# A change to a kernel

A Trainium2 kernel in raw Bass. Each change is traced through the code before it is run; then its result is given, and at the end why.

## The inputs

From the reference program:

~~~python
kernel_name = 'mk_audio_tower_d1_tok_audfeat256_r4_925321'
~~~

The reference program's inputs, by name, type and shape:

~~~text
x: float32 [128, 64, 750]
L0_tok_w: float32 [1, 64]
L0_tok_b: float32 [1]
L0_attn_w_qkv: float32 [192, 64]
L0_attn_b_qkv: float32 [192]
L0_attn_w_proj: float32 [64, 64]
L0_attn_b_proj: float32 [64]
L0_attn_scale: float32 []
L0_attn_riem_scale: float32 []
L0_attn_grassman_scale: float32 []
L0_attn_bn_gamma: float32 [24]
L0_attn_bn_beta: float32 [24]
L0_attn_bn_mean: float32 [24]
L0_attn_bn_var: float32 [24]
L0_attn_conv_w: float32 [8, 24]
L0_attn_conv_b: float32 [8]
L0_ffn_route_id: int32 [64]
L0_ffn_Wi: float32 [128, 64]
L0_ffn_bi: float32 [128]
L0_ffn_Wr: float32 [2, 16, 128, 128]
L0_ffn_br: float32 [2, 16, 128]
L0_ffn_Ws: float32 [2, 1, 128, 128]
L0_ffn_bs: float32 [2, 1, 128]
L0_ffn_Wo: float32 [64, 128]
L0_ffn_bo: float32 [64]
~~~

## The kernel

This version passes the check below. Parts that the changes do not touch are left out, as marked.

~~~python
from contextlib import ExitStack
import numpy as np
import concourse.bass as bass
import concourse.mybir as mybir
F32 = mybir.dt.float32
BF16 = mybir.dt.bfloat16
I32 = mybir.dt.int32
ALU = mybir.AluOpType
ACT = mybir.ActivationFunctionType
AX = mybir.AxisListType
B, C, T = 128, 64, 750
WIN = 8
N = (T + WIN - 1) // WIN
NP = 96
TP = N * WIN
H, D = 8, 8
PAIRS = B // 2
NT, NTAU = 6, 12
HID, EXP, LAYERS = 128, 16, 2
GP = 16
NG = PAIRS // GP
CP = 4
NCH = PAIRS // CP
HALF = TP // 2
LN_EPS = 1e-5
# ... lines 26 to 32 stand in the diff
        pool_step = ctx.enter_context(sem("pool_step"))
        dve_step = ctx.enter_context(sem("dve_step"))
        act_step = ctx.enter_context(sem("act_step"))
        pe_step = ctx.enter_context(sem("pe_step"))
        upper = ctx.enter_context(nc.sbuf_tensor("upper", [128, 1], F32))
        mask4 = ctx.enter_context(nc.sbuf_tensor("mask4", [128, 4], F32))
# ... lines 39 to 43 left out
        w_in = ctx.enter_context(nc.sbuf_tensor("w_in", [128, 6, 64], F32))
        wr_in = ctx.enter_context(nc.sbuf_tensor("wr_in", [128, 34, 128], F32))
        wi_in = ctx.enter_context(nc.sbuf_tensor("wi_in", [128, 64], F32))
# ... lines 47 to 51 left out
        ps_t = ctx.enter_context(nc.psum_tensor("ps_t", [128, 4, 512], F32))
# ... lines 53 to 56 left out
        def _(sp):
            def load(dst, src):
                sp.dma_start(dst, src).then_inc(param_in, 16)
# ... lines 60 to 96 left out
            sp.wait_ge(param_in, 16 * len(LOADS))
        n_loads = len(LOADS)
        @block.gpsimd
        def _(pool):
            done = 0
            def step(ins):
                nonlocal done
                done += 1
                ins.then_inc(pool_step, 1)
                pool.wait_ge(pool_step, done)
# ... lines 107 to 122 left out
                                    pattern=[[-8, 16]], channel_multiplier=1))
            step(pool.affine_select(out=m, in_=m, compare_op=ALU.is_ge, fill=0.0, base=7,
                                    pattern=[[8, 16]], channel_multiplier=-1))
            diagonal(k["delta_q"][:], 0, [[-8, 16], [-1, 8]], 1)
            for part in range(3):
                diagonal(k["pair_sel"][32 * part:32 * part + 32], 0, [[-2, GP], [-1, 2], [0, 64]], 1)
# ... lines 129 to 134 stand in the diff
        @block.vector
        def _(dve):
            done = 0
            def step(ins):
                nonlocal done
                done += 1
                ins.then_inc(dve_step, 1)
                dve.wait_ge(dve_step, done)
# ... lines 143 to 166 left out
            step(dve.tensor_scalar(k["score_w"][:], k["score_w"][:], tokw[:, 0:1], None, ALU.mult))
# ... lines 168 to 181 left out
                    step(dve.tensor_copy(k["w_bd"][q, s, q], ps_t[q, 0, s * 128 + 64 * b:s * 128 + 64 * b + 64]))
# ... lines 183 to 188 left out
                step(dve.tensor_copy(k["wi_bd"][q, b, :], ps_t[q, 1, 0:128]))
            step(dve.tensor_copy(k["wo_t"][:], ps_t[:, 1, 128:192]))
            step(dve.tensor_copy(k["ffn_bias"][:, 0:35], ps_t[:, 1, 192:227]))
            for l in range(LAYERS):
                dve.wait_ge(pe_step, 3)
                step(dve.tensor_tensor(shared_t[:, l, :], ps_t[:, 2, l * 128:l * 128 + 128], k["ident"][:], ALU.add))
# ... lines 195 to 215 left out
        def _(pe):
            pe.wait_ge(param_in, 16 * n_loads)
            pe.wait_ge(pool_step, marks["pool"])
            for s in range(4):
                mm = pe.transpose(ps_t[0:64, 0, s * 128:s * 128 + 128], w_in[:, s, :], k["ident"][:])
            mm = pe.transpose(ps_t[0:64, 1, 0:128], wi_in[:, :], k["ident"][:])
            for s in range(4):
                mm = pe.matmul(ps_t[64:128, 0, s * 128:s * 128 + 128], w_in[:, s, :], k["ident"][:], start=True, stop=True)
            mm.then_inc(pe_step, 1)
            pe.matmul(ps_t[64:128, 1, 0:128], wi_in[:, :], k["ident"][:], start=True, stop=True)
            pe.transpose(ps_t[:, 1, 128:192], wo_in[:, :], k["ident"][0:64, 0:64])
            pe.transpose(ps_t[:, 1, 192:227], bias_in[0:35, :], k["ident"][0:35, 0:35]).then_inc(pe_step, 1)
            for l in range(LAYERS):
                mm = pe.transpose(ps_t[:, 2, l * 128:l * 128 + 128], wr_in[:, 32 + l, :], k["ident"][:])
            mm.then_inc(pe_step, 1)
            for n in range(8):
                if n == 0:
                    pe.wait_ge(dve_step, marks["weights out"])
                if n >= 2:
                    pe.wait_ge(dve_step, marks["shared out"] + 4 * (n - 1))
# ... lines 236 to 246 stand in the diff
        scores_out = ctx.enter_context(sem("scores_out"))
        shifted = ctx.enter_context(sem("shifted"))
        exps = ctx.enter_context(sem("exps"))
        dve_step = ctx.enter_context(sem("dve_step"))
# ... lines 251 to 258 stand in the diff
        parts = ctx.enter_context(nc.sbuf_tensor("parts", [96, TP], BF16))
        prod = ctx.enter_context(nc.sbuf_tensor("prod", [128, 2, TP], F32))
# ... lines 261 to 300 stand in the diff
                act.activation(soft[:].rearrange("p w k -> p (w k)").rearrange("p (a t) -> p a t", a=2),
                               ps_score[:, :, 0:HALF], ACT.Identity, bias=k["tok_bias"][:, 0:1]).then_inc(scores_out, 1)
                act.wait_ge(shifted, g + 1)
# ... lines 304 to 358 stand in the diff
        pads = ctx.enter_context(sem("pads"))
        mean_done = ctx.enter_context(sem("mean_done"))
        centered = ctx.enter_context(sem("centered"))
        squared = ctx.enter_context(sem("squared"))
        var_done = ctx.enter_context(sem("var_done"))
        std_done = ctx.enter_context(sem("std_done"))
        rstd_done = ctx.enter_context(sem("rstd_done"))
        xn_done = ctx.enter_context(sem("xn_done"))
        qk_done = ctx.enter_context(sem("qk_done"))
        qk_out = ctx.enter_context(sem("qk_out"))
        tok_done = ctx.enter_context(sem("tok_done"))
        tok_out = ctx.enter_context(sem("tok_out"))
        gram_done = ctx.enter_context(sem("gram_done"))
        gram_out = ctx.enter_context(sem("gram_out"))
        stored = [ctx.enter_context(sem(f"stored{a}")) for a in range(2)]
        xc = ctx.enter_context(nc.sbuf_tensor("xc", [128, 2, CP, NP], F32))
        sq = ctx.enter_context(nc.sbuf_tensor("sq_ln", [128, 2, CP, NP], F32))
        rstd = ctx.enter_context(nc.sbuf_tensor("rstd", [128, 2, CP, NP], F32))
        xn = ctx.enter_context(nc.sbuf_tensor("xn", [128, 2, CP, NP], F32))
        tok = ctx.enter_context(nc.sbuf_tensor("tok", [96, 2, CP, 2, 192], F32))
        ps_mean = ctx.enter_context(nc.psum_tensor("ps_mean", [128, 512], F32))
        ps_var = ctx.enter_context(nc.psum_tensor("ps_var", [128, 512], F32))
        ps_qk = ctx.enter_context(nc.psum_tensor("ps_qk", [128, 2, 512], F32))
        ps_tok = ctx.enter_context(nc.psum_tensor("ps_tok", [96, 2, 512], F32))
        ps_gram = ctx.enter_context(nc.psum_tensor("ps_gram", [128, 512], F32))
        block = ctx.enter_context(nc.Block())
        W = CP * NP
        def flat(view):
            return view.rearrange("p r m -> p (r m)")
        @block.sync
        def _(sp):
            def store(c, a):
                sp.wait_ge(tok_out, CP * (c + 1))
                sp.dma_start(v_dram[bass.ds(c * 2 * CP, 2 * CP)].rearrange("b m f -> m b f"),
                             tok[:, a].rearrange("p r b f -> p (r b) f")[:, :, 128:192]).then_inc(stored[a], 16)
                sp.dma_start(top_dram[bass.ds(c * 2 * CP, 2 * CP)].rearrange("b m f -> m b f"),
                             tok[0:8, a].rearrange("p r b f -> p (r b) f")[:, :, 0:128]).then_inc(stored[a], 16)
            with sp.Fori(0, (NCH) // 2) as twice:
                c = twice * 2
                store(c, 0)
                store(c + 1, 1)
            for a in range(2):
# ... lines 401 to 473 stand in the diff
    with ExitStack() as ctx:
        top_in = ctx.enter_context(sem("top_in"))
        aug_zero = ctx.enter_context(sem("aug_zero"))
        turned = ctx.enter_context(sem("turned"))
        dve_step = ctx.enter_context(sem("dve_step"))
        roots = ctx.enter_context(sem("roots"))
        m_turned = ctx.enter_context(sem("m_turned"))
        aug = ctx.enter_context(nc.sbuf_tensor("aug", [128, KH, D, 2 * D], F32))
        top = ctx.enter_context(nc.sbuf_tensor("top", [128, D, KH, D], F32))
        rows = ctx.enter_context(nc.sbuf_tensor("head_rows", [128, KH, D, D], F32))
# ... lines 484 to 493 left out
        ps_turn = ctx.enter_context(nc.psum_tensor("ps_turn", [128, 8, 512], F32))
# ... lines 495 to 497 left out
        def _(sp):
            sp.dma_start(top[:].rearrange("p n k d -> p (n k d)"), top_dram.rearrange("b m f -> b (m f)")).then_inc(top_in, 16)
# ... lines 500 to 506 left out
        def _(act):
            act.wait_ge(dve_step, DIAG_STEP)
            act.activation(rs[:], diag[:], ACT.Sqrt).then_inc(roots, 1)
        @block.vector
        def _(dve):
            done = 0
            def step(ins):
                nonlocal done
                done += 1
                ins.then_inc(dve_step, 1)
                dve.wait_ge(dve_step, done)
# ... lines 518 to 594 left out
def attend(nc, q_cm, k_cm, m_t, o_cm, v_dram, k):
    sem = nc.semaphore
    N2 = 2 * N
    with ExitStack() as ctx:
# ... lines 599 to 611 left out
        sq = sb("sq", [128, 6, 2 * N2])
# ... lines 613 to 619 left out
        ps_dot = ctx.enter_context(nc.psum_tensor("ps_dot", [128, 2, 512], F32))
        ps_a = ctx.enter_context(nc.psum_tensor("ps_a", [128, 3, 512], F32))
        ps_x = ctx.enter_context(nc.psum_tensor("ps_x", [128, 512], F32))
        ps_b = ctx.enter_context(nc.psum_tensor("ps_b", [128, 512], F32))
        ps_o = ctx.enter_context(nc.psum_tensor("ps_o", [128, 512], F32))
# ... lines 625 to 713 left out
            def step(i, a, has_prev, has_next):
                prev = i - 1
                pe.wait_ge(s["q_ready"], i + 1)
                pe.wait_ge(s["keys_ready"], 3 * (i + 1))
                pe.wait_ge(s["turned_ready"], i + 1)
                for g in range(6):
                    j, mi = divmod(g, 2)
                    if has_prev or g >= 2:
                        pe.wait_ge(s["squared"], 6 * i + g - 1)
                    for t in (2 * j, 2 * j + 1):
                        mm = pe.matmul(ps_dot[:, g % 2, N2 * (t % 2):N2 * (t % 2) + N2],
                                       k_blk[:, a, mi * NT + t].rearrange("p k h m -> p (k h m)"), q_z[:, a, :], start=True, stop=True)
                    mm.then_inc(s["dots_done"], 1)
                    if has_prev and g == 0:
                        soft(prev, 1 - a, 0)
                    if has_prev and g == 2:
                        soft(prev, 1 - a, 1)
                    if has_next and g == 3:
                        turn_keys(i + 1, 1 - a)
                if has_prev:
                    pe.wait_ge(s["sub_done"], prev + 1)
                for j in range(3):
                    for t in (2 * j, 2 * j + 1):
                        mm = pe.matmul(ps_a[:, j, N2 * (t % 2):N2 * (t % 2) + N2], k_mix[:, a, t].rearrange("p q o m -> p (q o m)"),
                                       q_z[:, a, :], start=(t % 2 == 0), stop=False, skip_group_check=True)
                    if j == 2:
                        mm.then_inc(s["keys_used"], 1)
                    for mi in range(2):
                        pe.wait_ge(s["squared"], 6 * i + 2 * j + mi + 1)
                        mm = pe.matmul(ps_a[64 * mi:64 * mi + 64, j, 0:2 * N2], k["mix_w"][:], sq[:, 2 * j + mi, :],
                                       start=False, stop=True, skip_group_check=True)
                mm.then_inc(s["mixed"], 1)
                if has_prev:
                    soft(prev, 1 - a, 2)
# ... lines 748 to 766 left out
            def step(i, a, has_prev, has_next):
                for g in range(6):
                    if has_prev and g == 0:
                        act.wait_ge(s["mixed"], i)
                    act.wait_ge(s["dots_done"], 6 * i + g + 1)
                    act.activation(sq[:, g, :], ps_dot[:, g % 2, 0:2 * N2], ACT.Square).then_inc(s["squared"], 1)
                    if has_prev and g == 2:
                        shift_out(i - 1)
                    if has_next and g == 3:
                        turned_out(i + 1, 1 - a)
                if has_prev:
                    exps(i - 1)
# ... lines 779 to 783 left out
        def _(dve):
# ... lines 785 to 802 left out
            def output(i):
# ... lines 804 to 806 left out
                dve.tensor_tensor(o_cm[:, span(i, 1), 0:N].rearrange("p i n -> p (i n)"), ps_o[:, 0:N], inv[:], ALU.mult).then_inc(s["out_done"], 1)
            def shifted(prev, first=False):
                dve.wait_ge(s["max_out"], prev + 1)
                dve.wait_ge(s["av_done"], prev)
                dve.tensor_tensor(prob[:].rearrange("p (j t) n -> p j t n", t=2), ps_a[:, :, 0:2 * N2].rearrange("p j (t n) -> p j t n", t=2),
                                  shift[:].unsqueeze(1).unsqueeze(1).broadcast_to([128, 3, 2, N2]), ALU.subtract).then_inc(s["sub_done"], 1)
            def sums_of(prev):
                dve.wait_ge(s["exp_done"], prev + 1)
                dve.tensor_reduce(sums[:, 0, :], prob[:, 0:4, :].rearrange("p t n -> p n t"), AX.X, ALU.add)
                dve.tensor_tensor(sums[:, 1, :], prob[:, 4, :], prob[:, 5, :], ALU.add).then_inc(s["sum_done"], 1)
            def step(i, a, has_prev, has_next):
                if has_prev:
                    maxima(i - 1)
                if has_next:
                    queries(i + 1, 1 - a)
                if has_prev:
                    shifted(i - 1)
                    if has_prev == "two":
                        output(i - 2)
                    sums_of(i - 1)
# ... lines 827 to 842 left out
def feed_forward(nc, tokens, o_cm, out, k):
    sem = nc.semaphore
    with ExitStack() as ctx:
# ... lines 846 to 848 left out
        stored = [ctx.enter_context(sem(f"out_stored{a}")) for a in range(2)]
        def sb(name, shape):
            return ctx.enter_context(nc.sbuf_tensor(name, shape, F32))
        h1 = sb("h1", [128, 2, CP, N])
        xc = sb("f_xc", [128, 2, CP, N])
        sq = sb("f_sq", [128, 2, CP, N])
        rstd = sb("f_rstd", [128, 2, CP, N])
        xn = sb("f_xn", [128, 2, CP, N])
        hid = sb("hid", [128, 3, CP, 2, N])
        w_sel = sb("w_sel", [128, 2, CP, LAYERS, HID + 1])
        rows = sb("rows", [N, 2, CP, 2 * C])
        ps = ctx.enter_context(nc.psum_tensor("ps_f", [128, 8, 512], F32))
        block = ctx.enter_context(nc.Block())
        W = CP * N
        def flat(view):
            return view.rearrange("p r m -> p (r m)")
        @block.sync
        def _(sp):
            def store(c, a):
                sp.wait_ge(s["row_out"], CP * (c + 1))
                sp.dma_start(out[span(c, 2 * CP)].rearrange("b n f -> n b f"),
                             rows[:, a].rearrange("n r (b f) -> n (r b) f", b=2)).then_inc(stored[a], 16)
            with sp.Fori(0, (NCH) // 2) as twice:
                c = twice * 2
                store(c, 0)
                store(c + 1, 1)
            for a in range(2):
                sp.wait_ge(stored[a], 16 * NCH // 2)
        @block.gpsimd
        def _(pool):
            def select(c, a):
                if not (isinstance(c, int) and c < 2):
                    pool.wait_ge(s["lay_out"], 2 * CP * (c - 1))
                for r in range(CP):
                    e = pool.value_load(k["route"][0:1, span(c * CP + r, 1)], min_val=0, max_val=EXP)
                    pool.tensor_copy(w_sel[:, a, r].rearrange("p l f -> p (l f)"),
                                     k["ffn_w"][:, bass.ds(e, 1)].rearrange("p e l f -> p (e l f)")).then_inc(s["sel_done"], 1)
            select(0, 0)
            select(1, 1)
            with pool.Fori(1, (NCH) // 2) as twice:
                c = twice * 2
                select(c, 0)
# ... lines 891 to 976 stand in the diff
            return ctx.enter_context(nc.sbuf_tensor(name, shape, dt))
        k = {
            "ident": sb("ident", [128, 128]), "ident_g": sb("ident_g", [128, 4, 128]),
            "score_w": sb("score_w", [128, GP, 32]), "pair_sel": sb("pair_sel", [96, GP, 128], BF16),
            "mean_w": sb("mean_w", [128, 128]), "w_bd": sb("w_bd", [128, 4, 128]), "w_tok": sb("w_tok", [128, 2, 192]),
            "wi_bd": sb("wi_bd", [128, 2, HID]), "wo_t": sb("wo_t", [128, C]), "mask16": sb("mask16", [128, 16]),
            "delta_q": sb("delta_q", [128, 16, 8]), "delta": sb("delta", [128, 8]), "hmask": sb("hmask", [128, 8]),
            "conv1": sb("conv1", [128, 8]), "mix_w": sb("mix_w", [128, 64]), "conv_const": sb("conv_const", [128, 1]),
            "vmask": sb("vmask", [128, NT, H]), "den_w": sb("den_w", [128, 2, 64]), "tok_bias": sb("tok_bias", [32, 1]),
            "qkv_bias": sb("qkv_bias", [128, 3]), "proj_bias": sb("proj_bias", [128, 1]), "ln_eps": sb("ln_eps", [128, 1]),
            "bias_row": sb("bias_row", [96, 2, 192]), "bo_row": sb("bo_row", [N, 2, C]),
            "ffn_w": sb("ffn_w", [128, EXP + 1, LAYERS, HID + 1]), "ffn_bias": sb("ffn_bias", [128, 35]),
            "route_in": sb("route_in", [1, PAIRS], I32), "route": sb("route", [1, PAIRS], I32),
        }
# ... lines 991 to 998 stand in the diff
                project(nc, tokens, q_cm, k_cm, gram, v_dram, top_dram, k)
                orthogonalise(nc, gram, m_t, top_dram, k)
            attend(nc, q_cm, k_cm, m_t, q_cm, v_dram, k)
            feed_forward(nc, tokens, q_cm, out, k)
_PARAMS = {
    "tok_w": "L0_tok_w", "tok_b": "L0_tok_b", "w_qkv": "L0_attn_w_qkv", "b_qkv": "L0_attn_b_qkv", "w_proj": "L0_attn_w_proj",
# ... lines 1005 to 1029 left out
~~~

## The check

Each version is built for the chip and then run in the instruction-level simulator with its race detector on. The run must end, and the outputs must be finite and agree with the reference within bounds. A version can fail by a data race, a semaphore race, a deadlock, NaN or inf, wrong values, a read of memory that it has not written, or a refusal by the build. The simulator fills memory that was never written with NaN and refuses most reads of bytes that still belong to an earlier tile.

## Change 1, to the kernel above

~~~diff
--- before.py
+++ after.py
@@ -26,7 +26,7 @@
 BN_EPS = 1e-5
 def raw(ap, offset, pattern):
     return bass.AP(ap.tensor, offset, pattern)
-def constants(nc, sb, p, k):
+def constants(nc, p, x_g, x_in, k):
     sem = nc.semaphore
     with ExitStack() as ctx:
         param_in = ctx.enter_context(sem("param_in"))
@@ -129,6 +129,8 @@
             marks["pool"] = done
         @block.scalar
         def _(act):
+            for g in range(2):
+                load_group(act, p["x"], x_g, x_in, g, g)
             act.wait_ge(dve_step, 2)
             act.activation(bn_rows[:, 3, :], bn_rows[:, 3, :], ACT.Sqrt).then_inc(act_step, 1)
             act.activation(bn_col[:, :, 1], bn_col[:, :, 1], ACT.Sqrt).then_inc(act_step, 1)
@@ -236,11 +238,16 @@
                 for q in range(4):
                     mm = pe.transpose(ps_t[:, 3 if n % 2 else 0, q * 128:q * 128 + 128], wr_in[:, 4 * n + q, :], k["ident"][:])
                 mm.then_inc(pe_step, 1)
-def pool_windows(nc, x, tokens, k):
+GROUP_LOADS = GP // 4
+def load_group(eng, x, x_g, x_in, g, a):
+    rows = x.rearrange("b f t -> (b f) t").rearrange("(n p) t -> p n t", p=128)
+    for q in range(GROUP_LOADS):
+        at = g * GP + 4 * q
+        eng.dma_start(x_g[:, a, 4 * q:4 * q + 4, 0:T],
+                      rows[:, slice(at, at + 4) if isinstance(g, int) else bass.ds(at, 4), :]).then_inc(x_in[a], 16)
+def pool_windows(nc, x, x_g, x_in, tokens, k):
     sem = nc.semaphore
-    rows = x.rearrange("b f t -> (b f) t").rearrange("(n p) t -> p n t", p=128)
     with ExitStack() as ctx:
-        x_in = [ctx.enter_context(sem(f"x_in{a}")) for a in range(2)]
         x_used = ctx.enter_context(sem("x_used"))
         pad_zero = ctx.enter_context(sem("pad_zero"))
         scores_done = ctx.enter_context(sem("scores_done"))
@@ -251,8 +258,6 @@
         weights_done = ctx.enter_context(sem("weights_done"))
         spread_done = ctx.enter_context(sem("spread_done"))
         spread_used = ctx.enter_context(sem("spread_used"))
-        prod_done = ctx.enter_context(sem("prod_done"))
-        x_g = ctx.enter_context(nc.sbuf_tensor("x_g", [128, 2, GP, TP], F32))
         soft = ctx.enter_context(nc.sbuf_tensor("soft", [32, N, WIN], F32))
         rest = ctx.enter_context(nc.sbuf_tensor("rest", [32, TP], F32))
         stat = ctx.enter_context(nc.sbuf_tensor("stat", [32, 2, N], F32))
@@ -261,40 +266,48 @@
         ps_score = ctx.enter_context(nc.psum_tensor("ps_score", [32, 2, 512], F32))
         ps_spread = ctx.enter_context(nc.psum_tensor("ps_spread", [128, 4, 512], F32))
         block = ctx.enter_context(nc.Block())
-        LOADS_G = GP // 4
         @block.sync
         def _(sp):
-            with sp.Fori(0, (NG) // 2) as twice:
-                g = twice * 2
+            with sp.Fori(1, NG // 2) as n:
                 for a in range(2):
-                    sp.wait_ge(x_used, (g + a + 1) * 1)
-                    for q in range(LOADS_G):
-                        sp.dma_start(x_g[:, a, 4 * q:4 * q + 4, 0:T],
-                                     rows[:, bass.ds((g + a) * GP + 4 * q, 4), :]).then_inc(x_in[a], 16)
+                    sp.wait_ge(x_used, 2 * n + a - 1)
+                    load_group(sp, x, x_g, x_in, 2 * n + a, a)
+        def groups(eng, group):
+            with eng.Fori(0, NG // 2 - 1) as n:
+                group(2 * n, 0, n, True)
+                group(2 * n + 1, 1, n, True)
+            group(NG - 2, 0, NG // 2 - 1, True)
+            group(NG - 1, 1, NG // 2 - 1, False)
         @block.tensor
         def _(pe):
-            with pe.Fori(0, (NG) // 2) as twice:
-                g = twice * 2
-                for a in range(2):
-                    pe.wait_ge(x_in[a], (twice + 1) * 16 * LOADS_G)
-                    pe.wait_ge(pad_zero, 1)
-                    pe.wait_ge(scores_out, g + a + 1)
+            def score(a, n):
+                for half in range(2):
+                    mm = pe.matmul(ps_score[:, half, 0:HALF], k["score_w"][:, n, :], x_g[:, a, n, half * HALF:half * HALF + HALF],
+                                   start=(n == 0), stop=(n == GP - 1))
+                return mm
+            def group(g, a, twin, has_next):
+                if has_next:
+                    pe.wait_ge(x_in[1 - a], (twin + (1 if a else 0) + 1) * 16 * GROUP_LOADS)
+                    pe.wait_ge(scores_out, g + 1)
+                pe.wait_ge(weights_done, g + 1)
+                for n in range(GP):
+                    pe.wait_ge(spread_used, g * GP + n + 1)
                     for half in range(2):
-                        for n in range(GP):
-                            mm = pe.matmul(ps_score[:, half, 0:HALF], k["score_w"][:, n, :],
-                                           x_g[:, a, n, half * HALF:half * HALF + HALF],
-                                           start=(n == 0), stop=(n == GP - 1))
+                        mm = pe.matmul(ps_spread[:, 2 * (n % 2) + half, 0:HALF], k["pair_sel"][:, n, :],
+                                       parts[:, half * HALF:half * HALF + HALF], start=True, stop=True)
+                    mm.then_inc(spread_done, 1)
+                    if has_next:
+                        mm = score(1 - a, n)
+                if has_next:
                     mm.then_inc(scores_done, 1)
-                    pe.wait_ge(weights_done, g + a + 1)
-                    for n in range(GP):
-                        pe.wait_ge(spread_used, (g + a) * GP + n + 1)
-                        for half in range(2):
-                            mm = pe.matmul(ps_spread[:, 2 * (n % 2) + half, 0:HALF], k["pair_sel"][:, n, :],
-                                           parts[:, half * HALF:half * HALF + HALF], start=True, stop=True)
-                        mm.then_inc(spread_done, 1)
+            pe.wait_ge(x_in[0], 16 * GROUP_LOADS)
+            pe.wait_ge(pad_zero, 1)
+            for n in range(GP):
+                mm = score(0, n)
+            mm.then_inc(scores_done, 1)
+            groups(pe, group)
         @block.scalar
         def _(act):
-            act.sem_inc(scores_out, 1)
             with act.Fori(0, NG) as g:
                 act.wait_ge(scores_done, g + 1)
                 act.wait_ge(weights_done, g)
@@ -304,55 +317,61 @@
                 act.activation(soft[:], soft[:], ACT.Exp).then_inc(exps, 1)
         @block.vector
         def _(dve):
+            def softmax(i):
+                def step(n, ins):
+                    ins.then_inc(dve_step, 1)
+                    dve.wait_ge(dve_step, i * 8 + n)
+                def over(view):
+                    return view.unsqueeze(2).broadcast_to([32, N, WIN])
+                dve.wait_ge(scores_out, i + 1)
+                step(1, dve.tensor_reduce(stat[:, 0, :], soft[:], AX.X, ALU.max))
+                dve.tensor_tensor(soft[:], soft[:], over(stat[:, 0, :]), ALU.subtract).then_inc(shifted, 1)
+                dve.wait_ge(exps, i + 1)
+                step(2, dve.tensor_reduce(stat[:, 0, :], soft[:], AX.X, ALU.add))
+                step(3, dve.reciprocal(stat[:, 1, :], stat[:, 0, :]))
+                step(4, dve.tensor_tensor(soft[:], soft[:], over(stat[:, 1, :]), ALU.mult))
+                flat = soft[:].rearrange("p w k -> p (w k)")
+                dve.wait_ge(spread_done, i * GP)
+                step(5, dve.tensor_copy(parts[0:32, :], flat))
+                step(6, dve.tensor_tensor(rest[:], flat, parts[0:32, :], ALU.subtract))
+                step(7, dve.tensor_copy(parts[32:64, :], rest[:]))
+                step(8, dve.tensor_tensor(flat, rest[:], parts[32:64, :], ALU.subtract))
+                dve.tensor_copy(parts[64:96, :], flat).then_inc(weights_done, 1)
+            def group(g, a, twin, has_next):
+                for n in range(GP):
+                    dve.wait_ge(spread_done, g * GP + n + 1)
+                    dve.tensor_tensor(prod[:, n % 2, :].rearrange("p (a t) -> p a t", a=2),
+                                      x_g[:, a, n, :].rearrange("p (a t) -> p a t", a=2),
+                                      ps_spread[:, 2 * (n % 2):2 * (n % 2) + 2, 0:HALF], ALU.mult).then_inc(spread_used, 1)
+                    dve.wait_ge(spread_used, g * GP + n + 3)
+                    at = slice(g * GP + n, g * GP + n + 1) if isinstance(g, int) else bass.ds(g * GP + n, 1)
+                    dve.tensor_reduce(tokens[:, at, 0:N], prod[:, n % 2, :].rearrange("p (w k) -> p w k", k=WIN), AX.X, ALU.add)
+                dve.sem_inc(x_used, 1)
+                if has_next:
+                    softmax(g + 1)
             dve.memset(x_g[:, :, :, T:TP], 0.0).then_inc(pad_zero, 1)
-            dve.sem_inc(x_used, 2)
             dve.sem_inc(spread_used, 2)
-            with dve.Fori(0, (NG) // 2) as twice:
-                g = twice * 2
-                for a in range(2):
-                    i = g + a
-                    def step(n, ins):
-                        ins.then_inc(dve_step, 1)
-                        dve.wait_ge(dve_step, i * 8 + n)
-                    def over(view):
-                        return view.unsqueeze(2).broadcast_to([32, N, WIN])
-                    dve.wait_ge(scores_out, i + 2)
-                    step(1, dve.tensor_reduce(stat[:, 0, :], soft[:], AX.X, ALU.max))
-                    dve.tensor_tensor(soft[:], soft[:], over(stat[:, 0, :]), ALU.subtract).then_inc(shifted, 1)
-                    dve.wait_ge(exps, i + 1)
-                    step(2, dve.tensor_reduce(stat[:, 0, :], soft[:], AX.X, ALU.add))
-                    step(3, dve.reciprocal(stat[:, 1, :], stat[:, 0, :]))
-                    dve.wait_ge(spread_done, i * GP)
-                    step(4, dve.tensor_tensor(soft[:], soft[:], over(stat[:, 1, :]), ALU.mult))
-                    flat = soft[:].rearrange("p w k -> p (w k)")
-                    step(5, dve.tensor_copy(parts[0:32, :], flat))
-                    step(6, dve.tensor_tensor(rest[:], flat, parts[0:32, :], ALU.subtract))
-                    step(7, dve.tensor_copy(parts[32:64, :], rest[:]))
-                    step(8, dve.tensor_tensor(flat, rest[:], parts[32:64, :], ALU.subtract))
-                    dve.tensor_copy(parts[64:96, :], flat).then_inc(weights_done, 1)
-                    for n in range(GP):
-                        dve.wait_ge(spread_done, i * GP + n + 1)
-                        ins = dve.tensor_tensor(prod[:, n % 2, :].rearrange("p (a t) -> p a t", a=2),
-                                                x_g[:, a, n, :].rearrange("p (a t) -> p a t", a=2),
-                                                ps_spread[:, 2 * (n % 2):2 * (n % 2) + 2, 0:HALF], ALU.mult)
-                        ins.then_inc(spread_used, 1)
-                        dve.wait_ge(spread_used, i * GP + n + 3)
-                        ins = dve.tensor_reduce(tokens[:, bass.ds(i * GP + n, 1), 0:N],
-                                                prod[:, n % 2, :].rearrange("p (w k) -> p w k", k=WIN), AX.X, ALU.add)
-                        ins.then_inc(prod_done, 1)
-                    ins = dve.sem_inc(x_used, 1)
+            softmax(0)
+            groups(dve, group)
 def span(c, n):
     return slice(c * n, c * n + n) if isinstance(c, int) else bass.ds(c * n, n)
-def two_stages(eng, count, first, second):
-    first(0, 0, 0)
+def two_stages(eng, count, first, second, order):
+    def both(c, a, n):
+        for stage, part in order:
+            if stage:
+                second(part, c, a, n)
+            else:
+                first(part, c + 1, 1 - a, n + a)
+    def alone(stage, which, c, a, n):
+        for s, part in order:
+            if s == which:
+                stage(part, c, a, n)
+    alone(first, 0, 0, 0, 0)
     with eng.Fori(0, count // 2 - 1) as n:
-        first(2 * n + 1, 1, n)
-        second(2 * n, 0, n)
-        first(2 * n + 2, 0, n + 1)
-        second(2 * n + 1, 1, n)
-    first(count - 1, 1, count // 2 - 1)
-    second(count - 2, 0, count // 2 - 1)
-    second(count - 1, 1, count // 2 - 1)
+        both(2 * n, 0, n)
+        both(2 * n + 1, 1, n)
+    both(count - 2, 0, count // 2 - 1)
+    alone(second, 1, count - 1, 1, count // 2 - 1)
 def project(nc, tokens, q_cm, k_cm, gram, v_dram, top_dram, k):
     sem = nc.semaphore
     with ExitStack() as ctx:
@@ -401,73 +420,82 @@
                 sp.wait_ge(stored[a], 32 * NCH // 2)
         @block.tensor
         def _(pe):
-            def norm(c, a, n):
-                pe.wait_ge(pads, c + 1)
-                pe.wait_ge(centered, c)
-                pe.matmul(ps_mean[:, 0:W], k["mean_w"][:], tokens[:, span(c, CP), :], start=True, stop=True).then_inc(mean_done, 1)
-                pe.wait_ge(squared, c + 1)
-                pe.wait_ge(std_done, c)
-                pe.matmul(ps_var[:, 0:W], k["mean_w"][:], flat(sq[:, a]), start=True, stop=True).then_inc(var_done, 1)
-            def products(c, a, n):
-                pe.wait_ge(xn_done, c + 1)
-                pe.wait_ge(qk_out, 2 * c)
-                for s in range(2):
-                    pe.matmul(ps_qk[:, s, 0:W], k["w_bd"][:, s, :], flat(xn[:, a]), start=True, stop=True).then_inc(qk_done, 1)
-                for r in range(CP):
+            def norm(part, c, a, n):
+                if part == 0:
+                    pe.wait_ge(pads, c + 1)
+                    pe.wait_ge(centered, c)
+                    pe.matmul(ps_mean[:, 0:W], k["mean_w"][:], tokens[:, span(c, CP), :], start=True, stop=True).then_inc(mean_done, 1)
+                if part == 1:
+                    pe.wait_ge(squared, c + 1)
+                    pe.wait_ge(std_done, c)
+                    pe.matmul(ps_var[:, 0:W], k["mean_w"][:], flat(sq[:, a]), start=True, stop=True).then_inc(var_done, 1)
+            def products(part, c, a, n):
+                if part == 0:
+                    pe.wait_ge(xn_done, c + 1)
+                    pe.wait_ge(qk_out, 2 * c)
+                    for s in range(2):
+                        pe.matmul(ps_qk[:, s, 0:W], k["w_bd"][:, s, :], flat(xn[:, a]), start=True, stop=True).then_inc(qk_done, 1)
+                for r in ((0, 1), (2, 3))[part]:
                     pe.wait_ge(tok_out, CP * c + max(r - 1, 0))
                     pe.matmul(ps_tok[:, r % 2, 0:384], xn[:, a, r, :], k["w_tok"][:].rearrange("p b f -> p (b f)"),
                               start=True, stop=True).then_inc(tok_done, 1)
-                pe.wait_ge(gram_out, c)
-                pe.wait_ge(tok_out, CP * (c + 1))
-                for r in range(CP):
-                    for b in range(2):
-                        for j in range(4):
-                            rows = tok[0:N, a, r, b, 32 * j:32 * j + 32]
-                            mm = pe.matmul(ps_gram[32 * j:32 * j + 32, 64 * r + 32 * b:64 * r + 32 * b + 32], rows, rows,
-                                           start=True, stop=True)
-                mm.then_inc(gram_done, 1)
-            two_stages(pe, NCH, norm, products)
+                if part == 1:
+                    pe.wait_ge(gram_out, c)
+                    pe.wait_ge(tok_out, CP * (c + 1))
+                    for r in range(CP):
+                        for b in range(2):
+                            for j in range(4):
+                                rows = tok[0:N, a, r, b, 32 * j:32 * j + 32]
+                                mm = pe.matmul(ps_gram[32 * j:32 * j + 32, 64 * r + 32 * b:64 * r + 32 * b + 32], rows, rows,
+                                               start=True, stop=True)
+                    mm.then_inc(gram_done, 1)
+            two_stages(pe, NCH, norm, products, [(0, 0), (1, 0), (0, 1), (1, 1)])
         @block.scalar
         def _(act):
-            def norm(c, a, n):
-                act.wait_ge(centered, c + 1)
-                act.wait_ge(var_done, c)
-                act.activation(sq[:, a], xc[:, a], ACT.Square).then_inc(squared, 1)
-                act.wait_ge(var_done, c + 1)
-                act.wait_ge(xn_done, c)
-                act.activation(flat(rstd[:, a]), ps_var[:, 0:W], ACT.Sqrt, bias=k["ln_eps"][:, 0:1]).then_inc(std_done, 1)
-            def products(c, a, n):
-                at = span(c, CP)
-                for s, out in enumerate((q_cm, k_cm)):
-                    act.wait_ge(qk_done, 2 * c + s + 1)
-                    act.activation(out[:, at, :], ps_qk[:, s, 0:W].rearrange("p (r m) -> p r m", r=CP), ACT.Identity,
-                                   bias=k["qkv_bias"][:, s:s + 1]).then_inc(qk_out, 1)
-                at = span(c, 2 * CP)
-                act.wait_ge(gram_done, c + 1)
-                act.activation(gram[:, at, :], ps_gram[:, 0:256].rearrange("p (b e) -> p b e", e=32), ACT.Copy).then_inc(gram_out, 1)
-            two_stages(act, NCH, norm, products)
+            def norm(part, c, a, n):
+                if part == 0:
+                    act.wait_ge(centered, c + 1)
+                    act.wait_ge(var_done, c)
+                    act.activation(sq[:, a], xc[:, a], ACT.Square).then_inc(squared, 1)
+                if part == 1:
+                    act.wait_ge(var_done, c + 1)
+                    act.wait_ge(xn_done, c)
+                    act.activation(flat(rstd[:, a]), ps_var[:, 0:W], ACT.Sqrt, bias=k["ln_eps"][:, 0:1]).then_inc(std_done, 1)
+            def products(part, c, a, n):
+                if part == 0:
+                    for s, out in enumerate((q_cm, k_cm)):
+                        act.wait_ge(qk_done, 2 * c + s + 1)
+                        act.activation(out[:, span(c, CP), :], ps_qk[:, s, 0:W].rearrange("p (r m) -> p r m", r=CP), ACT.Identity,
+                                       bias=k["qkv_bias"][:, s:s + 1]).then_inc(qk_out, 1)
+                if part == 1:
+                    act.wait_ge(gram_done, c + 1)
+                    act.activation(gram[:, span(c, 2 * CP), :], ps_gram[:, 0:256].rearrange("p (b e) -> p b e", e=32), ACT.Copy).then_inc(gram_out, 1)
+            two_stages(act, NCH, norm, products, [(0, 0), (1, 0), (0, 1), (1, 1)])
         @block.vector
         def _(dve):
-            def norm(c, a, n):
+            def norm(part, c, a, n):
                 at = span(c, CP)
-                dve.tensor_copy(tokens[:, at, N:NP], tokens[:, at, N - 2:N]).then_inc(pads, 1)
-                dve.wait_ge(mean_done, c + 1)
-                dve.tensor_tensor(xc[:, a], tokens[:, at, :], ps_mean[:, 0:W].rearrange("p (r m) -> p r m", r=CP),
-                                  ALU.subtract).then_inc(centered, 1)
-                dve.wait_ge(std_done, c + 1)
-                dve.reciprocal(rstd[:, a], rstd[:, a]).then_inc(rstd_done, 1)
-                dve.wait_ge(rstd_done, c + 1)
-                if not (isinstance(c, int) and c == 0):
-                    dve.wait_ge(tok_done, CP * (c - 1))
-                dve.tensor_tensor(xn[:, a], xc[:, a], rstd[:, a], ALU.mult).then_inc(xn_done, 1)
-            def products(c, a, n):
-                dve.wait_ge(stored[a], 32 * n)
-                dve.wait_ge(gram_done, c)
-                for r in range(CP):
+                if part == 0:
+                    dve.tensor_copy(tokens[:, at, N:NP], tokens[:, at, N - 2:N]).then_inc(pads, 1)
+                    dve.wait_ge(mean_done, c + 1)
+                    dve.tensor_tensor(xc[:, a], tokens[:, at, :], ps_mean[:, 0:W].rearrange("p (r m) -> p r m", r=CP),
+                                      ALU.subtract).then_inc(centered, 1)
+                if part == 1:
+                    dve.wait_ge(std_done, c + 1)
+                    dve.reciprocal(rstd[:, a], rstd[:, a]).then_inc(rstd_done, 1)
+                    dve.wait_ge(rstd_done, c + 1)
+                    if not (isinstance(c, int) and c == 0):
+                        dve.wait_ge(tok_done, CP * (c - 1))
+                    dve.tensor_tensor(xn[:, a], xc[:, a], rstd[:, a], ALU.mult).then_inc(xn_done, 1)
+            def products(part, c, a, n):
+                if part == 0:
+                    dve.wait_ge(stored[a], 32 * n)
+                    dve.wait_ge(gram_done, c)
+                for r in ((0, 1), (2, 3))[part]:
                     dve.wait_ge(tok_done, CP * c + r + 1)
                     dve.tensor_tensor(tok[:, a, r].rearrange("p b f -> p (b f)"), ps_tok[:, r % 2, 0:384],
                                       k["bias_row"][:].rearrange("p b f -> p (b f)"), ALU.add).then_inc(tok_out, 1)
-            two_stages(dve, NCH, norm, products)
+            two_stages(dve, NCH, norm, products, [(0, 0), (1, 0), (0, 1), (1, 1)])
 def orthogonalise(nc, gram, m_t, top_dram, k):
     sem = nc.semaphore
     KH = 2 * H
@@ -891,86 +919,101 @@
                 select(c + 1, 1)
         @block.tensor
         def _(pe):
-            def norm(c, a, n):
-                pe.wait_ge(s["h1_done"], c)
-                pe.matmul(ps[:, 0, 0:W], k["w_bd"][:, 3, :], o_cm[:, span(c, CP), 0:N], start=True, stop=True).then_inc(s["proj_done"], 1)
-                pe.wait_ge(s["h1_done"], c + 1)
-                pe.wait_ge(s["centered"], c)
-                pe.matmul(ps[:, 1, 0:W], k["mean_w"][:], flat(h1[:, a]), start=True, stop=True).then_inc(s["mean_done"], 1)
-                pe.wait_ge(s["squared"], c + 1)
-                pe.wait_ge(s["std_done"], c)
-                pe.matmul(ps[:, 2, 0:W], k["mean_w"][:], flat(sq[:, a]), start=True, stop=True).then_inc(s["var_done"], 1)
-            def layers(c, a, n):
-                pe.wait_ge(s["xn_done"], c + 1)
-                for b in range(2):
-                    pe.wait_ge(s["hid_out"], 2 * c + b)
-                    pe.matmul(ps[:, 3, 0:W], k["wi_bd"][:, b, :], flat(xn[:, a]), start=True, stop=True).then_inc(s["hid_done"], 1)
-                pe.wait_ge(s["hid_out"], 2 * c + 2)
-                for l in range(LAYERS):
+            def norm(part, c, a, n):
+                if part == 0:
+                    pe.wait_ge(s["h1_done"], c)
+                    pe.matmul(ps[:, 0, 0:W], k["w_bd"][:, 3, :], o_cm[:, span(c, CP), 0:N], start=True, stop=True).then_inc(s["proj_done"], 1)
+                if part == 1:
+                    pe.wait_ge(s["h1_done"], c + 1)
+                    pe.wait_ge(s["centered"], c)
+                    pe.matmul(ps[:, 1, 0:W], k["mean_w"][:], flat(h1[:, a]), start=True, stop=True).then_inc(s["mean_done"], 1)
+                if part == 2:
+                    pe.wait_ge(s["squared"], c + 1)
+                    pe.wait_ge(s["std_done"], c)
+                    pe.matmul(ps[:, 2, 0:W], k["mean_w"][:], flat(sq[:, a]), start=True, stop=True).then_inc(s["var_done"], 1)
+            def layer(l, c, a):
+                for r in range(CP):
+                    u = l * CP + r
+                    if l == 0:
+                        pe.wait_ge(s["sel_done"], CP * c + r + 1)
+                    else:
+                        pe.wait_ge(s["lay_out"], 2 * CP * c + r + 1)
+                    pe.wait_ge(s["lay_out"], 2 * CP * c + max(u - 1, 0))
+                    pe.matmul(ps[:, 4 + u % 2, 0:2 * N], w_sel[:, a, r, l, 0:HID], hid[:, l, r].rearrange("p b n -> p (b n)"),
+                              start=True, stop=True).then_inc(s["lay_done"], 1)
+            def layers(part, c, a, n):
+                if part == 0:
+                    pe.wait_ge(s["xn_done"], c + 1)
+                    pe.wait_ge(s["hid_out"], 2 * c)
+                    for b in range(2):
+                        pe.matmul(ps[:, (3, 7)[b], 0:W], k["wi_bd"][:, b, :], flat(xn[:, a]), start=True, stop=True).then_inc(s["hid_done"], 1)
+                if part == 1:
+                    pe.wait_ge(s["hid_out"], 2 * c + 2)
+                    layer(0, c, a)
+                if part == 2:
+                    layer(1, c, a)
                     for r in range(CP):
-                        u = l * CP + r
-                        pe.wait_ge(s["sel_done"], CP * c + r + 1)
-                        pe.wait_ge(s["lay_out"], 2 * CP * c + (u - 1 if u else 0))
-                        if l:
-                            pe.wait_ge(s["lay_out"], 2 * CP * c + r + 1)
-                        pe.matmul(ps[:, 4 + u % 2, 0:2 * N], w_sel[:, a, r, l, 0:HID], hid[:, l, r].rearrange("p b n -> p (b n)"),
-                                  start=True, stop=True).then_inc(s["lay_done"], 1)
-                for r in range(CP):
-                    pe.wait_ge(s["lay_out"], 2 * CP * c + CP + r + 1)
-                    pe.wait_ge(s["row_out"], CP * c + max(r - 1, 0))
-                    o = ps[0:N, 6 + r % 2, 0:2 * C]
-                    pe.matmul(o, h1[:, a, r, :], k["ident"][:], start=True, stop=False, skip_group_check=True)
-                    for b in range(2):
-                        mm = pe.matmul(o[:, C * b:C * b + C], hid[:, 2, r, b, :], k["wo_t"][:], start=False, stop=True, skip_group_check=True)
-                    mm.then_inc(s["out_done"], 1)
-            two_stages(pe, NCH, norm, layers)
+                        pe.wait_ge(s["lay_out"], 2 * CP * c + CP + r + 1)
+                        pe.wait_ge(s["row_out"], CP * c)
+                        o = ps[0:N, 6, 2 * C * r:2 * C * r + 2 * C]
+                        pe.matmul(o, h1[:, a, r, :], k["ident"][:], start=True, stop=False, skip_group_check=True)
+                        for b in range(2):
+                            mm = pe.matmul(o[:, C * b:C * b + C], hid[:, 2, r, b, :], k["wo_t"][:], start=False, stop=True, skip_group_check=True)
+                        mm.then_inc(s["out_done"], 1)
+            two_stages(pe, NCH, norm, layers, [(0, 0), (1, 0), (0, 1), (1, 1), (0, 2), (1, 2)])
         @block.scalar
         def _(act):
-            def norm(c, a, n):
-                act.wait_ge(s["centered"], c + 1)
-                act.wait_ge(s["var_done"], c)
-                act.activation(sq[:, a], xc[:, a], ACT.Square).then_inc(s["squared"], 1)
-                act.wait_ge(s["var_done"], c + 1)
-                act.wait_ge(s["xn_done"], c)
-                act.activation(flat(rstd[:, a]), ps[:, 2, 0:W], ACT.Sqrt, bias=k["ln_eps"][:, 0:1]).then_inc(s["std_done"], 1)
-            def layers(c, a, n):
-                for b in range(2):
-                    act.wait_ge(s["hid_done"], 2 * c + b + 1)
+            def norm(part, c, a, n):
+                if part == 1:
+                    act.wait_ge(s["centered"], c + 1)
+                    act.wait_ge(s["var_done"], c)
+                    act.activation(sq[:, a], xc[:, a], ACT.Square).then_inc(s["squared"], 1)
+                if part == 2:
+                    act.wait_ge(s["var_done"], c + 1)
+                    act.wait_ge(s["xn_done"], c)
+                    act.activation(flat(rstd[:, a]), ps[:, 2, 0:W], ACT.Sqrt, bias=k["ln_eps"][:, 0:1]).then_inc(s["std_done"], 1)
+            def layers(part, c, a, n):
+                if part == 0:
                     act.wait_ge(s["lay_done"], 2 * CP * c)
-                    act.activation(hid[:, 0, :, b, :], ps[:, 3, 0:W].rearrange("p (r n) -> p r n", r=CP), ACT.Relu,
-                                   bias=k["ffn_bias"][:, 34:35]).then_inc(s["hid_out"], 1)
-                for l in range(LAYERS):
-                    for r in range(CP):
-                        u = l * CP + r
-                        act.wait_ge(s["lay_done"], 2 * CP * c + u + 1)
-                        act.wait_ge(s["out_done"], CP * c)
-                        act.activation(hid[:, l + 1, r].rearrange("p b n -> p (b n)"), ps[:, 4 + u % 2, 0:2 * N], ACT.Relu,
-                                       bias=w_sel[:, a, r, l, HID:HID + 1]).then_inc(s["lay_out"], 1)
-            two_stages(act, NCH, norm, layers)
+                    for b in range(2):
+                        act.wait_ge(s["hid_done"], 2 * c + b + 1)
+                        act.activation(hid[:, 0, :, b, :], ps[:, (3, 7)[b], 0:W].rearrange("p (r n) -> p r n", r=CP), ACT.Relu,
+                                       bias=k["ffn_bias"][:, 34:35]).then_inc(s["hid_out"], 1)
+                    return
+                l = part - 1
+                act.wait_ge(s["out_done"], CP * c)
+                for r in range(CP):
+                    u = l * CP + r
+                    act.wait_ge(s["lay_done"], 2 * CP * c + u + 1)
+                    act.activation(hid[:, l + 1, r].rearrange("p b n -> p (b n)"), ps[:, 4 + u % 2, 0:2 * N], ACT.Relu,
+                                   bias=w_sel[:, a, r, l, HID:HID + 1]).then_inc(s["lay_out"], 1)
+            two_stages(act, NCH, norm, layers, [(1, 0), (0, 1), (1, 1), (0, 2), (1, 2)])
         @block.vector
         def _(dve):
-            def norm(c, a, n):
-                dve.wait_ge(s["proj_done"], c + 1)
-                if not (isinstance(c, int) and c < 2):
-                    dve.wait_ge(s["out_done"], CP * (c - 1))
-                dve.scalar_tensor_tensor(out=h1[:, a], in0=ps[:, 0, 0:W].rearrange("p (r n) -> p r n", r=CP), scalar=k["proj_bias"][:, 0:1],
-                                         in1=tokens[:, span(c, CP), 0:N], op0=ALU.add, op1=ALU.add).then_inc(s["h1_done"], 1)
-                dve.wait_ge(s["mean_done"], c + 1)
-                dve.wait_ge(s["h1_done"], c + 1)
-                dve.tensor_tensor(flat(xc[:, a]), flat(h1[:, a]), ps[:, 1, 0:W], ALU.subtract).then_inc(s["centered"], 1)
-                dve.wait_ge(s["std_done"], c + 1)
-                dve.reciprocal(rstd[:, a], rstd[:, a]).then_inc(s["rstd_done"], 1)
-                dve.wait_ge(s["rstd_done"], c + 1)
-                if not (isinstance(c, int) and c < 2):
-                    dve.wait_ge(s["hid_done"], 2 * (c - 1))
-                dve.tensor_tensor(xn[:, a], xc[:, a], rstd[:, a], ALU.mult).then_inc(s["xn_done"], 1)
-            def layers(c, a, n):
+            def norm(part, c, a, n):
+                if part == 0:
+                    dve.wait_ge(s["proj_done"], c + 1)
+                    if not (isinstance(c, int) and c < 2):
+                        dve.wait_ge(s["out_done"], CP * (c - 1))
+                    dve.scalar_tensor_tensor(out=h1[:, a], in0=ps[:, 0, 0:W].rearrange("p (r n) -> p r n", r=CP), scalar=k["proj_bias"][:, 0:1],
+                                             in1=tokens[:, span(c, CP), 0:N], op0=ALU.add, op1=ALU.add).then_inc(s["h1_done"], 1)
+                    dve.wait_ge(s["mean_done"], c + 1)
+                    dve.wait_ge(s["h1_done"], c + 1)
+                    dve.tensor_tensor(flat(xc[:, a]), flat(h1[:, a]), ps[:, 1, 0:W], ALU.subtract).then_inc(s["centered"], 1)
+                if part == 1:
+                    dve.wait_ge(s["std_done"], c + 1)
+                    dve.reciprocal(rstd[:, a], rstd[:, a]).then_inc(s["rstd_done"], 1)
+                    dve.wait_ge(s["rstd_done"], c + 1)
+                    if not (isinstance(c, int) and c < 2):
+                        dve.wait_ge(s["hid_done"], 2 * (c - 1))
+                    dve.tensor_tensor(xn[:, a], xc[:, a], rstd[:, a], ALU.mult).then_inc(s["xn_done"], 1)
+            def layers(part, c, a, n):
                 dve.wait_ge(stored[a], 16 * n)
                 for r in range(CP):
                     dve.wait_ge(s["out_done"], CP * c + r + 1)
-                    dve.tensor_tensor(rows[:, a, r, :], ps[0:N, 6 + r % 2, 0:2 * C], k["bo_row"][:].rearrange("p b f -> p (b f)"),
+                    dve.tensor_tensor(rows[:, a, r, :], ps[0:N, 6, 2 * C * r:2 * C * r + 2 * C], k["bo_row"][:].rearrange("p b f -> p (b f)"),
                                       ALU.add).then_inc(s["row_out"], 1)
-            two_stages(dve, NCH, norm, layers)
+            two_stages(dve, NCH, norm, layers, [(0, 0), (0, 1), (1, 0)])
 def audio_layer(nc, p, out, debug=None):
     with ExitStack() as ctx:
         def sb(name, shape, dt=F32):
@@ -991,8 +1034,11 @@
         tokens = sb("tokens", [128, PAIRS, NP])
         v_dram = nc.dram_tensor("v_rows", (B, NP, C), F32).ap()
         top_dram = nc.dram_tensor("top_rows", (B, D, 2 * C), F32).ap()
-        constants(nc, sb, p, k)
-        pool_windows(nc, p["x"], tokens, k)
+        with ExitStack() as first:
+            x_g = first.enter_context(nc.sbuf_tensor("x_g", [128, 2, GP, TP], F32))
+            x_in = [first.enter_context(nc.semaphore(f"x_in{a}")) for a in range(2)]
+            constants(nc, p, x_g, x_in, k)
+            pool_windows(nc, p["x"], x_g, x_in, tokens, k)
         with nc.sbuf_tensor("q_cm", [128, PAIRS, NP], F32) as q_cm, nc.sbuf_tensor("k_cm", [128, PAIRS, NP], F32) as k_cm, \
                 nc.sbuf_tensor("m_t", [128, PAIRS, D], F32) as m_t:
             with nc.sbuf_tensor("gram", [128, B, 32], F32) as gram:
~~~

### Trace

1. Hunks in order.
- `constants` loses `sb` and gains `x_g`, `x_in`. Its scalar block issues `load_group` for groups 0 and 1.
- `load_group` is new: four DMAs per group on `x_in[a]`. `x_g` and `x_in` are hoisted; `prod_done` goes.
- `pool_windows`: sync loads only groups 2 and 3. PE interleaves scores of group g+1 with spreads of group g. The initial increments of `scores_out` and `x_used` go. DVE is split into `softmax` and `group`.
- `two_stages` takes an `order` of parts.
- `project`: norm and products are cut into two parts on PE, ACT and DVE.
- `feed_forward`: three parts. Hidden products use banks 3 and 7; the output rows all use bank 6, columns 128r to 128r+127, instead of banks 6 and 7.
- `audio_layer`: new scope for `x_g` and `x_in`.

2. Do the early loads have bytes and a reader's wait? `x_g` is 2*16*752*4 = 96256 bytes per partition, allocated before `constants`. The visible constants, `tokens` (24576) and weight inputs (about 19 KiB) leave ample room under 208 KiB; the left-out scratch cannot be added. The loads write columns 0:750, while the memset writes 750:752. PE opens with `pe.wait_ge(x_in[0], 16 * GROUP_LOADS)` = 64, the full total of four DMAs, then `pad_zero`. Whether a left-out line of `constants` still names `sb` is not visible; the printed allocations use `ctx.enter_context`.

3. Pool counts, NG = 4. PE group 0 waits `x_in[1]` ≥ 64; group 1 (twin 0, a 1) waits `x_in[0]` ≥ 128; group 2 (twin 1, a 0) waits `x_in[1]` ≥ 128; group 3 has no next. Sync runs n=1 only: `x_used` ≥ 1 before load 2, ≥ 2 before load 3. DVE gives these after groups 0 and 1. Before that increment, `spread_used` at n=15 reaches g*16+18, so the last product has read `x_g`. PE's own score read of the same slot precedes `scores_done`, which the softmax chain waits on. The refill is ordered.

4. Could PE, ACT and DVE block there? PE scores 0, ACT passes `scores_done` 1 and `weights_done` 0, DVE softmax 0 passes `scores_out` 1 and gives `weights_done` 1. PE group 0 waits `scores_out` 1, then spreads with `spread_used` 1, 2 (primed to 2), and so on. Its end gives `scores_done` 2, ACT copies after `weights_done` 1, and DVE softmax 1 follows group 0. In the middle, group 1 needs `weights_done` 2 and load 2, both available. Last, group 3 needs `weights_done` 4 from softmax 3. No cycle.

5. Are `parts` and `ps_score` overwritten early? Step 5 of softmax follows `spread_done` ≥ 16i, so all earlier spreads have read `parts`. `ps_score` is rewritten only after `scores_out` ≥ g+1. Spread banks are reused after `spread_used` g*16+n+1, which means product n-2 has read them. Dropping `prod_done` removes no wait. `dve_step` values are 8i+1 to 8i+8, consistent.

6. `two_stages` indices. NCH = 16. The first trip is both(0,0,0): first(1,1,0), second(0,0,0). Then both(1,1,0) gives first(2,0,1). In the middle, n=3: both(6,0,3), both(7,1,3). The end is both(14,0,7), then second(15,1,7). `stored[a]` thresholds receive c//2 in each case.

7. `project`, chunk c=0. PE does norm0(1), products0(0) with tok r=0,1, norm1(1), products1(0). PE norm1(1) needs `squared` 2, from ACT norm0(1), from DVE norm0(1), from `mean_done` 2, already issued. DVE products0 needs `tok_done` 1 and 2, given by PE products0. DVE norm1(1) needs `std_done` 2; ACT reaches it after `qk_done`. PE r=2 needs `tok_out` 1, r=3 needs 2; gram needs `tok_out` 4, which DVE products1 gives from `tok_done` 3 and 4. With c=15 the tail repeats this without norm. `xn` reuse is held by `tok_done` CP*(c-1). No cycle and no unguarded slot.

8. `feed_forward` order, c=0. PE norm0(1), layers0(0) (`xn_done` 1, `hid_out` 0), norm1(1) (`h1_done` 2), layers1(0) (`hid_out` 2), norm2(1) (`squared` 2), layers2(0). ACT layers0(0), then norm1(1) after `centered` 2, then layer 0, norm2(1), layer 1. DVE finishes norm(1) on `std_done` 2 before the rows; PE does not need those rows until `row_out` ≥ 4 in chunk 1. No deadlock.

9. Hidden banks and `hid`. Banks 3 and 7 are rewritten after `hid_out` ≥ 2c. ACT overwrites `hid[:, 0]` after `lay_done` 8c and the other layers after `out_done` 4c. Banks 4 and 5 are guarded by `lay_out` 8c+max(u-1,0). These hold.

10. Is bank 6 kept from two engines at once? PE now waits `pe.wait_ge(s["row_out"], CP * c)` for every r. At c=0 that is 0 for r=0,1,2,3. DVE waits `s["out_done"]` ≥ r+1 and reads `ps[0:N, 6, 128r...]`. After r=0, `out_done` is 1 and DVE may read bank 6, columns 0:128, partitions 0:94. PE next needs only `lay_out` 4+2 = 6, which ACT gives with no dependence on DVE's row additions, then writes bank 6, columns 128:256, on the same partitions. Nothing orders this read against this write. The columns are disjoint, and each `start=True` follows the previous row's completed group, so values are intact by bytes and bits.

11. Disjoint columns do not help on the bank: the Trainium skill's PSUM page states that a TensorE write and a VectorE read in one bank and quadrant at once collide even at different columns. Formerly `6 + r % 2` with `CP * c + max(r - 1, 0)` put row r+1 in the other bank and held row r+2 until row r was read. That separation is gone. At chunk c=7 the threshold is 28 for all four rows, so it recurs; at c=15 likewise.

12. Weighing: counts, indices and queue order close everywhere, so deadlock and wrong values look unlikely. The one open place is bank 6 in `feed_forward`, where PE row r+1 and DVE row r are unordered. ACT's pacing of `lay_out` may keep them apart in time, so meeting it is possible rather than certain. The forecast is a PSUM bank conflict between the output matmuls and the row additions.

Verdict before the run: it fails with a data race (chance of passing: 38 in 100).

### Result

The version failed with a data race.

~~~text
PsumBankConflict: PSUM bank conflict (core 0): DVE READ(ps_f) and the earlier PE WRITE(ps_f) both use PSUM bank 6, partitions 0-31, and nothing orders them: the earlier instruction is PE instruction #4018 and engine DVE is only synchronized with PE instructions through #4009.
Prior Instruction I-3462 :  PE Matmult out=[dt.float32@ps_f_set+3520:[[4096, 94], [1, 64]]] in=[dt.float32@wo_t_set:[[64, 128], [1, 64]], dt.float32@hid_set+2162:[[2256, 128], [1, 94]]] start_tensor_calc=False stop_tensor_calc=True tile_size=(128, 128) tile_position=(0, 0)  update:S[f_out_done]++1
Current Instruction I-3904 : DVE TensorTensor wait:S[f_out_done]>=R[DVE_tmp_3901] out=[dt.float32@rows_set:[[1024, 94], [1, 128]]] in=[dt.float32@ps_f_set+3072:[[4096, 94], [1, 128]], dt.float32@bo_row_set:[[128, 94], [1, 128]]] op=AluOpType.add  update:S[f_row_out]++1
~~~

## Trying a fix

Step 10 found this. In the message, DVE's read at 3072 is row 0 of bank 6; PE #4018 writes 3520, row 3, b=1. Three matmuls per row make #4009 row 0's last. All four rows must finish before DVE reads.

~~~diff
--- before.py
+++ after.py
@@ -1010,6 +1010,6 @@
             def layers(part, c, a, n):
                 dve.wait_ge(stored[a], 16 * n)
+                dve.wait_ge(s["out_done"], CP * (c + 1))
                 for r in range(CP):
-                    dve.wait_ge(s["out_done"], CP * c + r + 1)
                     dve.tensor_tensor(rows[:, a, r, :], ps[0:N, 6, 2 * C * r:2 * C * r + 2 * C], k["bo_row"][:].rearrange("p b f -> p (b f)"),
                                       ALU.add).then_inc(s["row_out"], 1)
~~~

DVE now reads bank 6 only after all four rows of its chunk; PE's `row_out` wait at `CP * c` already holds the next chunk's writes behind those reads. Within a chunk PE needs no row addition, and norm(c + 1) precedes it on DVE, so no cycle appears. Banks 3, 7, 4 and 5 keep their guards. The remaining risk is a later fault that the first one hid. Chance of passing: 90 in 100.

The patched version passed the check.

The run confirms that DVE's wait for all four rows and PE's `row_out` wait at `CP * c` together order every access to bank 6; the patched version was not run on a chip. It cures the fault and keeps the one-bank layout. It gives up row additions released while later rows are still being multiplied. "All four rows must finish" is too strong: with DVE's wait for each row kept, PE waiting for `row_out` at `CP * c + r` would also order them.

## Why change 1 failed

Two engines may not use one PSUM bank and quadrant at once, disjoint columns included; the rule is in the message and in the Trainium skill's PSUM page. Before the change, `6 + r % 2` put neighbouring rows in different banks, and `CP * c + max(r - 1, 0)` held row r until row r-2 was read. By that page a chip would be harmed when the accesses overlap in time, with error 1004 and mostly wrong read data; not run.

The trace in hindsight. The forecast was right, and for the real cause. Steps 10 and 11 decided it, and they hold. Step 12 names "PE row r+1 and DVE row r"; the reported pair is row 3 against row 0, which the same missing wait leaves open. Its doubt whether overlap in time is met is settled for the checker: the message objects that "nothing orders them". Whether the two overlap on a chip was not run. Step 2 left open the remaining space and any left-out use of `sb`; the build went through, which settles both. The patched version passed with no second fault behind the first, as steps 3 to 9 had argued.

To carry over. When matmul outputs that alternated between PSUM banks are packed into one bank, check that each read by another engine is ordered against every write to the same quadrants of that bank, the later writes of the same batch included, since disjoint columns do not separate two engines.
